# A change to a kernel

A Trainium2 kernel in raw Bass. Each change is traced through the code before it is run; then its result is given, and at the end why.

## The inputs

From the reference program:

~~~python
kernel_name = 'mk_adaln_d1_jaxref_r8_f9d887'
~~~

The reference program's inputs, by name, type and shape:

~~~text
L0_attn_x: float32 [4, 1024, 256]
L0_attn_Wq: float32 [256, 256]
L0_attn_Wk: float32 [256, 64]
L0_attn_Wv: float32 [256, 64]
L0_attn_Wout: float32 [256, 256]
L0_ffn_gate_w: float32 [64, 256]
L0_ffn_gate_bias: float32 [64]
L0_ffn_w1: float32 [64, 64, 256]
L0_ffn_w2: float32 [64, 256, 64]
L0_ffn_shared_up: float32 [256, 256]
L0_ffn_shared_down: float32 [256, 256]
L0_c: float32 [4, 256]
L0_wmod: float32 [256, 1536]
~~~

## The kernel

This version passes the check below. Parts that the changes do not touch are left out, as marked.

~~~python
from contextlib import ExitStack
import numpy as np
import concourse.bass as bass
from concourse import mybir
F32 = mybir.dt.float32
BF16 = mybir.dt.bfloat16
F32R = mybir.dt.float32r
ALU = mybir.AluOpType
ACT = mybir.ActivationFunctionType
AX = mybir.AxisListType
P = 128
B, T, C = 4, 1024, 256
NT = T // P
CK = C // P
NH, NKV, HD = 16, 4, 16
G = NH // NKV
NQK = NH + NKV
QKV = (NH + 2 * NKV) * HD
HALF = HD // 2
PARTS = 6
KS = PARTS * HD
E, NG, TOPG, TOPK = 64, 8, 4, 6
EG = E // NG
EI = 64
SH = 256
RSF = 2.5
TH = 512
NTH = T // TH
TPH = TH // P
NSH = SH // P
NCH = E * EI // P
NQ = NSH + NCH
RING = 4
UNROLL = RING
FREE = 2
MODS = (0, 1, 3, 4)
TURNS = NCH // UNROLL
assert TURNS == NT
STEPS = NTH * NKV * NT
MASKED, SENTINEL, CHOSEN = -3.0e38, -3.2e38, 3.0e38
LN_EPS, RMS_EPS, SUM_EPS = 1e-5, 1e-6, 1e-20
def hold(eng, held, sem, value):
    eng.wait_ge(sem, value)
    eng.sem_inc(held, 1)
class Chain:
    def __init__(self, eng, sem, held, base=0, row=None, per=0):
        self.eng, self.sem, self.held, self.base, self.row, self.per = eng, sem, held, base, row, per
        self.n = 0
    def add(self, ins):
        ins.then_inc(self.sem, 1)
        self.n += 1
    def settle(self, apart=False):
        k = self.base + self.n
        if self.row is not None:
            k = self.row * self.per + k
        if apart:
            hold(self.eng, self.held, self.sem, k)
        else:
            self.eng.wait_ge(self.sem, k)
    def step(self, ins, apart=False):
        self.add(ins)
        self.settle(apart)
NP = NT // 2
ENC_ROW = NTH * NKV - 1 + TPH
NORM_GROUPS = ((0, TPH), (TPH, TPH + 2), (TPH + 2, NT))
NORM_STEPS = (47, 51)
DVE_ROW = 112
POOL_ROW = 3
DVE_TILE = 13
POOL_TILE = 5
PASSES = ((0, 0), (0, 1), (1, 0))
def tile_of(per, n, k=0):
    return n * per + (per + k)
def half_of(q, g):
    return q * NTH + (g + 1 + NTH)
def half_before(q, g):
    return q * NTH + (g + 1)
def adaln_layer(nc, x, cT, wmod, wq, wk, wv, wout, gate_w, gate_bias, w1, w2, up, down, cos, sin,
                eye, before, out):
    wT = nc.dram_tensor("gate_weights_T", [E, T], F32, kind="Internal").ap()
    with ExitStack() as ctx:
        def sb(name, shape, dt=F32):
            return ctx.enter_context(nc.sbuf_tensor(name, shape, dt))
        def sb_under(name, shape, dt=F32):
            with nc.sbuf_tensor(name, shape, dt) as t:
                return t
        def sem(name):
            return ctx.enter_context(nc.semaphore(name))
        psum = ctx.enter_context(nc.psum_tensor("psum", [P, 8, 512], F32))
        ident = sb("ident", [P, P])
        ident_b = sb("ident_b", [P, P], BF16)
        cos_sb, sin_sb = sb("cos_sb", [P, NT, HALF]), sb("sin_sb", [P, NT, HALF])
        before_sb = sb("before_sb", [P, NG, NG])
        bias_sb = sb("bias_sb", [P, E])
        wqkv_parts = sb("wqkv_parts", [P, 2, CK, QKV], F32R)
        wout_sb = sb("wout_sb", [P, NKV, C])
        gate_parts = sb("gate_parts", [P, 2, CK, E], F32R)
        minus_half = sb("minus_half", [P, NT])
        c_sb = sb("c_sb", [P, CK, B])
        silu = sb("silu", [P, CK, B])
        modcol = sb("modcol", [P, len(MODS) * CK, B])
        modrow = sb("modrow", [P, 2, B, C])
        xs = sb("xs", [P, B * NT, C])
# ... lines 104 to 109 left out
        h1_parts = sb("h1_parts", [P, 2, CK, P], F32R)
        ssq = sb("ssq", [P, 2])
        rrms = sb("rrms", [P, 2])
        qk = sb("qk", [P, NQK * HD])
# ... lines 114 to 117 left out
        QT = sb("QT", [KS, NH, T], BF16)
        KT = sb("KT", [KS, NKV, T], BF16)
# ... lines 120 to 136 left out
        VW = E + 2
# ... lines 138 to 145 left out
        wmod_sb = flat[:, 0:CK * 6 * C].rearrange("p (k n) -> p k n", k=CK)
        siluB = flat[:, CK * 6 * C:CK * 6 * C + CK * B * P].rearrange("p (k b n) -> p k b n", k=CK, b=B)
        rowtmp = enc_flat[:, 0:2 * B * C]
        wqkv_full = enc_flat[:, 2 * B * C:2 * B * C + CK * QKV].rearrange("p (k n) -> p k n", k=CK)
        gate_full = enc_flat[:, 2 * B * C + CK * QKV:2 * B * C + CK * (QKV + E)].rearrange("p (k n) -> p k n", k=CK)
# ... lines 151 to 157 left out
        squares = o_den
        exp_T = tmp_all[:, :, :].rearrange("p a t -> p (a t)")[0:E, 0:T].rearrange("p (h t) -> p h t", h=2)
        wT_sb = tmp_all[:, :, :].rearrange("p a t -> p (a t)")[0:E, 0:T]
        x_loaded = sem("x_loaded")
        w_loaded = sem("w_loaded")
        wmod_loaded = sem("wmod_loaded")
        zeros_set = sem("zeros_set")
        dve_chain = sem("dve_chain")
        tile_chain = sem("tile_chain")
        stat_chain = sem("stat_chain")
        pool_chain = sem("pool_chain")
        pool_tile_chain = sem("pool_tile_chain")
        pool_stat_chain = sem("pool_stat_chain")
        held = sem("held")
        held_pool = sem("held_pool")
        held_sp = sem("held_sp")
        held_pe = sem("held_pe")
        consts_set = sem("consts_set")
        silu_exp = sem("silu_exp")
        silu_ready = sem("silu_ready")
        mod_cols = sem("mod_cols")
        mod_rows = sem("mod_rows")
        mod_done = sem("mod_done")
        mods_set = sem("mods_set")
        p_stats = sem("p_stats")
        p_rstd = sem("p_rstd")
# ... lines 184 to 190 left out
        p_rrms = sem("p_rrms")
        p_parts = sem("p_parts")
        p_qrep = sem("p_qrep")
        p_krep = sem("p_krep")
        p_stackT = sem("p_stackT")
        p_copied = sem("p_copied")
# ... lines 197 to 232 left out
        block = ctx.enter_context(nc.Block())
        def rows(eng, row):
            with eng.Fori(0, B - 1) as b:
                row(b, True)
            row(B - 1, False)
        def loads_before(b, i, slot):
            return b * TURNS + i if slot < 2 else b * (TURNS + 1) + i + 1
        @block.sync
        def _(sp):
            sp.dma_start(c_sb[:, :, :], cT.rearrange("(k p) b -> p k b", p=P)).then_inc(wmod_loaded, 16)
            sp.dma_start(wmod_sb, wmod.rearrange("(k p) n -> p k n", p=P)).then_inc(wmod_loaded, 16)
            sp.dma_start(xs[:, 0:NT, :], x[0:T, :].rearrange("(t p) c -> p t c", p=P)).then_inc(x_loaded, 16)
            sp.dma_start(ident[:, :], eye).then_inc(w_loaded, 16)
            sp.dma_start(wqkv_full[:, :, 0:C], wq.rearrange("(k p) n -> p k n", p=P)).then_inc(w_loaded, 16)
            sp.dma_start(wqkv_full[:, :, C:C + 64], wk.rearrange("(k p) n -> p k n", p=P)).then_inc(w_loaded, 16)
            sp.dma_start(wqkv_full[:, :, C + 64:QKV], wv.rearrange("(k p) n -> p k n", p=P)).then_inc(w_loaded, 16)
            sp.dma_start(gate_full, gate_w.rearrange("(k p) e -> p k e", p=P)).then_inc(w_loaded, 16)
            sp.dma_start(cos_sb[:, :, :], cos.rearrange("(t p) f -> p t f", p=P)).then_inc(w_loaded, 16)
            sp.dma_start(sin_sb[:, :, :], sin.rearrange("(t p) f -> p t f", p=P)).then_inc(w_loaded, 16)
            sp.dma_start(before_sb[:, :, :], before.unsqueeze(0).broadcast_to([P, NG, NG])).then_inc(w_loaded, 16)
            sp.dma_start(bias_sb[:, :], gate_bias.unsqueeze(0).broadcast_to([P, E])).then_inc(w_loaded, 16)
            sp.wait_ge(zeros_set, 1)
            wo = wout.rearrange("(k g h) c -> g h k c", k=NKV, g=G)
            for g in range(G):
                sp.dma_start(wout_sb[32 * g:32 * g + HD, :, :], wo[g]).then_inc(w_loaded, 16)
            sp.dma_start(xs[:, NT:B * NT, :], x[T:B * T, :].rearrange("(t p) c -> p t c", p=P)).then_inc(x_loaded, 16)
            def row(b, more):
                hold(sp, held_sp, w2_lo, b * NQ + FREE)
                for q in range(NSH):
                    sp.dma_start(w1_ring[:, q + 2, :, :],
                                 up[:, q * P:(q + 1) * P].rearrange("(k p) n -> p k n", p=P)
                                 ).then_inc(chunk_loaded[q + 2], 16)
                    sp.dma_start(w2_ring[:, q + 2, :], down[q * P:(q + 1) * P, :]).then_inc(chunk_loaded[q + 2], 16)
                hold(sp, held_sp, wT_copied, b + 1)
                sp.dma_start(wT, wT_sb).then_inc(wT_stored, 16)
                hold(sp, held_sp, wT_stored, b * 16 + 16)
                with sp.Fori(0, TURNS) as i:
                    for j in range(UNROLL):
                        hold(sp, held_sp, w2_lo, b * NQ + i * UNROLL + (NSH + j - RING + 1 + FREE))
                        hold(sp, held_sp, weighted, b * (2 * NCH) + i * (2 * UNROLL) + (2 * j + 2))
                        for k in range(2):
                            src = wT[bass.ds(i * 2 * UNROLL + (2 * j + k), 1), :].broadcast_to([EI, T])
                            sp.dma_start(gw_ring[EI * k:EI * k + EI, j, :], src).then_inc(gw_loaded[j], 16)
                        sp.dma_start(w1_ring[:, j, :, :],
                                     w1[:, bass.ds(i * UNROLL * P + j * P, P)].rearrange("(k p) n -> p k n", p=P)
                                     ).then_inc(chunk_loaded[j], 16)
                        sp.dma_start(w2_ring[:, j, :], w2[bass.ds(i * UNROLL * P + j * P, P), :]
                                     ).then_inc(chunk_loaded[j], 16)
                for h in range(2):
                    hold(sp, held_sp, row_done, b * 2 + (h + 1))
                    n = NT // 2
                    sp.dma_start(out[bass.ds(b * T + h * (T // 2), T // 2), :].rearrange("(t p) c -> p t c", p=P),
                                 xs[:, bass.ds(b * NT + h * n, n), :]).then_inc(stored, 16)
            rows(sp, row)
            hold(sp, held_sp, stored, B * 32)
        @block.tensor
        def _(pe):
            def psum_b(k):
                return psum[:, k, :].bitcast(BF16)
            pe.wait_ge(wmod_loaded, 32)
            pe.wait_ge(silu_ready, 1)
            for m, mod in enumerate(MODS):
                for k in range(CK):
                    o = psum[:, 0, (m * CK + k) * B:(m * CK + k + 1) * B]
                    for c in range(CK):
                        mm = pe.matmul(o, wmod_sb[:, c, mod * C + k * P:mod * C + (k + 1) * P], silu[:, c, :],
                                       start=(c == 0), stop=(c == CK - 1))
            mm.then_inc(mod_cols, 1)
            for r, mod in enumerate((2, 5)):
                for b in range(B):
                    o = psum[:, 1 + r * 2 + b // 2, (b % 2) * C:(b % 2 + 1) * C]
                    for c in range(CK):
                        mm = pe.matmul(o, siluB[:, c, b, :], wmod_sb[:, c, mod * C:(mod + 1) * C],
                                       start=(c == 0), stop=(c == CK - 1))
            mm.then_inc(mod_rows, 1)
            pe.wait_ge(w_loaded, 16 * 13)
            pe.wait_ge(consts_set, 1)
            pe.wait_ge(mod_done, 1)
            pe.sem_inc(chunk_used, FREE)
            pe.sem_inc(h_psum, NTH)
            pe.sem_inc(p_xnT, 1)
            pe.sem_inc(p_qkv, 1)
            pe.sem_inc(p_stackT, 3)
            def transpose_x(n):
                pe.wait_ge(p_xn, tile_of(1, n, 1))
                pe.wait_ge(p_mod, tile_of(1, n))
                for k in range(CK):
                    mm = pe.transpose(psum[:, 2, k * P:(k + 1) * P], xn1[:, k * P:(k + 1) * P], ident[:, :])
                mm.then_inc(p_xnT, 1)
            def project(n):
                pe.wait_ge(p_h, tile_of(1, n, 1))
                pe.wait_ge(p_copied, tile_of(3, n))
                for k in range(CK):
                    for a, c in PASSES:
                        mm = pe.matmul(psum[:, 3, 0:QKV], h1_parts[:, a, k, :], wqkv_parts[:, c, k, :],
                                       start=(k == 0 and (a, c) == PASSES[0]),
                                       stop=(k == CK - 1 and (a, c) == PASSES[-1]))
                mm.then_inc(p_qkv, 1)
            def transpose_stack(bank, heads):
                for i, h in enumerate(heads):
                    mm = pe.transpose(psum_b(bank)[0:KS, i * P:(i + 1) * P],
                                      stack[:, h, :, :].rearrange("p a d -> p (a d)"), ident_b[:, :])
                mm.then_inc(p_stackT, 1)
            def transpose_low(n):
                pe.wait_ge(p_parts, tile_of(1, n, 1))
                pe.wait_ge(p_qrep, tile_of(1, n, 1))
                transpose_stack(3, range(0, 8))
            def transpose_high(n, more):
                pe.wait_ge(p_copied, tile_of(3, n, 1))
                transpose_stack(3, range(8, NH))
                pe.wait_ge(p_krep, tile_of(1, n, 1))
                if more:
                    pe.wait_ge(p_mod, tile_of(1, n + 1, 1))
                transpose_stack(2, range(NH, NQK))
            transpose_x(0)
            with pe.Fori(0, NT - 1) as i:
                project(i)
                transpose_x(i + 1)
                transpose_low(i)
                transpose_high(i, True)
            project(NT - 1)
            transpose_low(NT - 1)
            transpose_high(NT - 1, False)
            def row(b, more):
                def logits(st, pair):
                    th, kv, s = st // (NKV * NT), st // NT % NKV, st % NT
                    n = 2 * st + pair
                    if n == 2:
                        pe.wait_ge(bank_read, b * (NT // 2) + 2)
                    if n >= 3:
                        pe.wait_ge(exp_done, b * 2 * STEPS + (n - 2))
                    for k in range(2):
                        mm = pe.matmul(psum[:, 2 * (n % 3) + k, :], KT[:, kv, s * P:(s + 1) * P],
                                       QT[:, kv * G + 2 * pair + k, th * TH:(th + 1) * TH], start=True, stop=True)
                    mm.then_inc(logits_ready, 1)
                def attend(st):
                    kv, s = st // NT % NKV, st % NT
# ... lines 370 to 374 left out
                    for g in range(G):
                        mm = pe.matmul(psum[32 * g:32 * g + 32, 6, :], V1[:, s, kv, :], probs[:, st % 3, g, :],
                                       start=(s == 0), stop=(s == NT - 1))
                    mm.then_inc(pv_done, 1)
                def project_out(i, kvs):
                    bank, col = (7, (i % 2) * C) if i < TPH else (i - TPH, 0)
# ... lines 381 to 506 left out
        def _(act):
            act.wait_ge(wmod_loaded, 32)
            act.activation(silu[:, :, :], c_sb[:, :, :], ACT.Exp, scale=-1.0).then_inc(silu_exp, 1)
            act.sem_inc(p_mod, 1)
            act.sem_inc(p_squares, 2)
# ... lines 512 to 515 left out
            act.sem_inc(hid_hi, NTH)
            def modulate_tile(n):
                act.wait_ge(p_xnT, tile_of(1, n, 1))
                act.wait_ge(p_qkv, tile_of(1, n))
                for k in range(CK):
                    for o in (h1_full[:, k, :], h1_parts[:, 0, k, :]):
                        a = act.activation(o, psum[:, 2, k * P:(k + 1) * P], ACT.Identity,
                                           bias=curmod1[:, k:k + 1], scale=curmod1[:, k + CK:k + CK + 1])
                a.then_inc(p_mod, 1)
            def square(n, i):
                act.wait_ge(p_qkv, tile_of(1, n, 1))
                act.activation(V1[:, bass.ds(i, 1), :, 0:HD].squeeze(1),
                               psum[:, 3, NQK * HD:QKV].rearrange("p (k d) -> p k d", k=NKV),
                               ACT.Copy).then_inc(p_v, 1)
                act.wait_ge(p_squares, tile_of(2, n))
                act.activation(squares[:, 0:NH * HD], psum[:, 3, 0:NH * HD], ACT.Square,
                               accum_out=ssq[:, 0:1]).then_inc(p_squares, 1)
                act.activation(squares[:, NH * HD:NQK * HD], psum[:, 3, NH * HD:NQK * HD], ACT.Square,
                               accum_out=ssq[:, 1:2]).then_inc(p_squares, 1)
            def replicate(n):
                act.wait_ge(p_parts, tile_of(1, n, 1))
                for src, dst in ((0, 1), (0, 3), (5, 2)):
                    a = act.activation(stack[:, 0:NH, dst, :], stack[:, 0:NH, src, :], ACT.Copy)
                a.then_inc(p_qrep, 1)
            def copy_stack(n, k, dst, bank):
                act.wait_ge(p_stackT, tile_of(3, n, k))
                h = dst.shape[1]
                act.activation(dst, psum[:, bank, :].bitcast(BF16)[0:KS, 0:h * P].rearrange("p (h t) -> p h t", h=h),
                               ACT.Copy).then_inc(p_copied, 1)
            def copy_low(n, i):
                copy_stack(n, 1, QT[:, 0:8, bass.ds(i * P, P)], 3)
            def copy_high(n, i):
                copy_stack(n, 2, QT[:, 8:16, bass.ds(i * P, P)], 3)
                copy_stack(n, 3, KT[:, :, bass.ds(i * P, P)], 2)
            modulate_tile(0)
            with act.Fori(0, NT - 1) as i:
                square(i, i)
                modulate_tile(i + 1)
                replicate(i)
                copy_low(i, i)
                copy_high(i, i)
            square(NT - 1, NT - 1)
            replicate(NT - 1)
            copy_low(NT - 1, NT - 1)
            copy_high(NT - 1, NT - 1)
            def row(b, more):
                def modulate_pair(p, bank):
                    act.wait_ge(xnT_ready, b * NP + (p + 1))
                    if p:
                        act.wait_ge(hT_ready, b * NP + min(p, 2))
                    for k in range(CK):
                        a = act.activation(h_full[p][:, k, :], psum[:, bank, 2 * k * P:2 * (k + 1) * P], ACT.Identity,
                                           bias=curmod2[:, k:k + 1], scale=curmod2[:, k + CK:k + CK + 1])
                    a.then_inc(h_modulated, 1)
                def expose(h):
                    act.wait_ge(logit_psum, b * 2 + (h + 1))
                    act.activation(exp_T[:, h, :], psum[0:E, 6 + h, :], ACT.Exp,
                                   scale=-1.0).then_inc(escore, 1)
# ... lines 574 to 649 left out
        def _(pool):
            pool.memset(wout_sb[:, :, :], 0.0).then_inc(zeros_set, 1)
            pool.memset(V1[:, :, :, HD:2 * HD], 1.0)
            pool.memset(minus_half[:, :], -0.5).then_inc(consts_set, 1)
            pool.wait_ge(consts_set, 1)
            pool.sem_inc(p_rstd, 1)
            pool.sem_inc(p_h, 1)
            pool.sem_inc(p_rrms, 1)
            pool.sem_inc(p_krep, 1)
            pool.sem_inc(w2_lo, FREE)
            def rstd_tile(n):
                ch = Chain(pool, pool_stat_chain, held_pool, 0, n, 1)
                hold(pool, held_pool, p_stats, tile_of(1, n, 1))
                ch.step(pool.tensor_scalar(rstd1[:, :], mv1[:, 1:2], LN_EPS, None, ALU.add))
                pool.tensor_tensor(rstd1[:, :], rstd1[:, :], minus_half[:, 0:1], ALU.pow).then_inc(p_rstd, 1)
            def lo_tile(n):
                hold(pool, held_pool, p_mod, tile_of(1, n, 1))
                pool.tensor_tensor(h1_parts[:, 1, :, :], h1_full[:, :, :], h1_parts[:, 0, :, :],
                                   ALU.subtract).then_inc(p_h, 1)
            def rms_tile(n):
                ch = Chain(pool, pool_tile_chain, held_pool, 0, n, POOL_TILE)
                hold(pool, held_pool, p_squares, tile_of(2, n, 2))
                ch.add(pool.tensor_scalar(rrms[:, 0:1], ssq[:, 0:1], 1.0 / (NH * HD), RMS_EPS, ALU.mult, ALU.add))
                ch.step(pool.tensor_scalar(rrms[:, 1:2], ssq[:, 1:2], 1.0 / (NKV * HD), RMS_EPS, ALU.mult, ALU.add))
                ch.step(pool.tensor_tensor(rrms[:, :], rrms[:, :], minus_half[:, 0:2], ALU.pow), apart=True)
                pool.tensor_scalar(rrms[:, 0:1], rrms[:, 0:1], HD ** -0.5, None, ALU.mult).then_inc(p_rrms, 1)
                return ch.n
            def keys_tile(n):
                ch = Chain(pool, pool_tile_chain, held_pool, 3, n, POOL_TILE)
                hold(pool, held_pool, p_parts, tile_of(1, n, 1))
                for src, dst in ((0, 2), (0, 4)):
                    ch.add(pool.tensor_copy(stack[:, NH:NQK, dst, :], stack[:, NH:NQK, src, :]))
                ch.settle(apart=True)
                pool.tensor_copy(stack[:, NH:NQK, 1, :], stack[:, NH:NQK, 5, :]).then_inc(p_krep, 1)
                assert 3 + ch.n == POOL_TILE
            rstd_tile(0)
            lo_tile(0)
            with pool.Fori(0, NT - 1) as i:
                rms_tile(i)
                rstd_tile(i + 1)
                lo_tile(i + 1)
                keys_tile(i)
            rms_tile(NT - 1)
            keys_tile(NT - 1)
            def row(b, more):
                ch = Chain(pool, pool_chain, held_pool, 0, b, POOL_ROW)
                for g, (lo, hi) in enumerate(NORM_GROUPS):
                    hold(pool, held_pool, stats_ready, b * 3 + (g + 1))
                    r = rstd2[:, lo:hi]
                    ch.step(pool.tensor_scalar(r, mv2[:, lo:hi, 1], LN_EPS, None, ALU.add))
                    pool.tensor_tensor(r, r, minus_half[:, lo:hi], ALU.pow).then_inc(rstd_ready, 1)
                assert ch.n == POOL_ROW
                def split_w1(hslot, slot, q):
                    hold(pool, held_pool, w1_hi, q + 1)
                    pool.tensor_tensor(w1_parts[:, 1, hslot, :, :], w1_ring[:, slot, :, :], w1_parts[:, 0, hslot, :, :],
                                       ALU.subtract).then_inc(w1_lo, 1)
                def split_w2(hslot, slot, q):
                    hold(pool, held_pool, w2_hi, q + 1)
                    pool.tensor_tensor(w2_parts[:, 1, hslot, :], w2_ring[:, slot, :], w2_parts[:, 0, hslot, :],
                                       ALU.subtract).then_inc(w2_lo, 1)
                nxt = b * NT + NT
                if more:
                    rstd_tile(nxt)
                split_w1(0, 2, b * NQ)
                split_w1(1, 3, b * NQ + 1)
                split_w2(0, 2, b * NQ)
                if more:
                    lo_tile(nxt)
                split_w2(1, 3, b * NQ + 1)
                split_w1(0, 0, b * NQ + NSH)
                def turn(i, second, first):
                    n = nxt + i
                    for j in range(UNROLL):
                        q = b * NQ + i * UNROLL + (NSH + j)
                        if j < UNROLL - 1 or not (isinstance(i, int) and i == TURNS - 1):
                            split_w1((j + 1) % 2, (j + 1) % RING, q + 1)
                        split_w2(j % 2, j, q)
                        if second and j == 0:
                            rms_tile(n)
                        if first and j == 1:
                            rstd_tile(n + 1)
                        if second and j == 2:
                            keys_tile(n)
                        if first and j == 3:
                            lo_tile(n + 1)
                with pool.Fori(0, TURNS - 1) as i:
                    turn(i, more, more)
                turn(TURNS - 1, more, False)
            rows(pool, row)
        @block.vector
        def _(dve):
# ... lines 741 to 749 left out
            su.step(dve.tensor_scalar(silu[:, :, :], silu[:, :, :], 1.0, None, ALU.add))
            su.step(dve.reciprocal(silu[:, :, :], silu[:, :, :]))
            su.step(dve.tensor_tensor(silu[:, :, :], silu[:, :, :], c_sb[:, :, :], ALU.mult))
            su.add(dve.tensor_copy(siluB.rearrange("p k b n -> p (k b) n"),
                                   silu[:, :, :].rearrange("p k b -> p (k b)").unsqueeze(2).broadcast_to([P, CK * B, P])))
            su.settle()
            dve.sem_inc(silu_ready, 1)
            dve.wait_ge(w_loaded, 16 * 13)
            su.add(dve.tensor_copy(ident_b[:, :], ident[:, :]))
            su.add(dve.tensor_copy(wqkv_parts[:, 0, :, :], wqkv_full))
            su.step(dve.tensor_copy(gate_parts[:, 0, :, :], gate_full))
            su.add(dve.tensor_tensor(wqkv_parts[:, 1, :, :], wqkv_full, wqkv_parts[:, 0, :, :], ALU.subtract))
            su.add(dve.tensor_tensor(gate_parts[:, 1, :, :], gate_full, gate_parts[:, 0, :, :], ALU.subtract))
            dve.wait_ge(mod_cols, 1)
            su.step(dve.tensor_copy(modcol[:, :, :].rearrange("p m b -> p (m b)"), psum[:, 0, 0:len(MODS) * CK * B]))
            for m in (1, 3):
                v = modcol[:, m * CK:(m + 1) * CK, :]
                su.add(dve.tensor_scalar(v, v, 1.0, None, ALU.add))
            dve.wait_ge(mod_rows, 1)
            for r in range(2):
                row = modrow[:, r, :, :].rearrange("p b c -> p (b c)")
                half = rowtmp[:, r * B * C:(r + 1) * B * C]
                for a, n in ((0, half.shape[1] // 2), (1, half.shape[1] // 2)):
                    hs, rs = half[:, a * n:(a + 1) * n], row[:, a * n:(a + 1) * n]
                    g = psum[:, 1 + 2 * r + a, :]
                    su.step(dve.tensor_scalar(hs, g, 0.0, 2.0, ALU.is_ge, ALU.mult))
                    su.step(dve.tensor_scalar(hs, hs, -1.0, None, ALU.add))
                    su.step(dve.tensor_tensor(rs, hs, g, ALU.mult))
                    su.step(dve.scalar_tensor_tensor(out=rs, in0=rs, scalar=0.25, in1=hs, op0=ALU.max, op1=ALU.mult))
            dve_setup = su.n
            dve.sem_inc(mod_done, 1)
            def stats_tile(n, b=None):
                ch = Chain(dve, stat_chain, held, 0, n, 2)
                hold(dve, held, p_xn, tile_of(1, n))
                ch.add(dve.bn_stats(stats1[:, :], xs[:, bass.ds(n, 1), :].squeeze(1)))
                if b is not None:
                    hold(dve, held, p_mod, tile_of(1, n))
                    dve.tensor_copy(curmod1[:, :], modcol[:, 0:2 * CK, bass.ds(b, 1)].squeeze(2)).then_inc(mods_set, 1)
                ch.settle(apart=True)
                ch.step(dve.bn_aggr(mv1[:, :], stats1[:, :]))
                if b is not None:
                    dve.wait_ge(mods_set, b + 1)
                dve.sem_inc(p_stats, 1)
            def normalise_tile(n):
                dve.wait_ge(p_rstd, tile_of(1, n, 1))
                dve.wait_ge(p_xnT, tile_of(1, n))
                dve.tensor_scalar(xn1[:, :], xs[:, bass.ds(n, 1), :].squeeze(1), mv1[:, 0:1], rstd1[:, 0:1],
                                  ALU.subtract, ALU.mult).then_inc(p_xn, 1)
            def rotate_tile(n, i):
                ch = Chain(dve, tile_chain, held, 0, n, DVE_TILE)
                dve.wait_ge(p_rrms, tile_of(1, n, 1))
                ch.add(dve.tensor_scalar(qk[:, 0:NH * HD], psum[:, 3, 0:NH * HD], rrms[:, 0:1], None, ALU.mult))
                ch.step(dve.tensor_scalar(qk[:, NH * HD:NQK * HD], psum[:, 3, NH * HD:NQK * HD], rrms[:, 1:2], None,
                                          ALU.mult))
                v = qk[:, :].rearrange("p (h d) -> p h d", h=NQK)
                cs = cos_sb[:, bass.ds(i, 1), :].broadcast_to([P, NQK, HALF])
                sn = sin_sb[:, bass.ds(i, 1), :].broadcast_to([P, NQK, HALF])
                for r, (part, tab) in enumerate(((0, cs), (1, sn), (1, cs), (0, sn))):
                    ch.add(dve.tensor_tensor(rope[r][:, :, :], v[:, :, part * HALF:(part + 1) * HALF], tab, ALU.mult))
                return ch
            def split_tile(n):
                ch = Chain(dve, tile_chain, held, 6, n, DVE_TILE)
                ch.settle()
                ch.add(dve.tensor_tensor(rot[:, :, 0:HALF], rope[0][:, :, :], rope[1][:, :, :], ALU.subtract))
                ch.step(dve.tensor_tensor(rot[:, :, HALF:HD], rope[2][:, :, :], rope[3][:, :, :], ALU.add))
                dve.wait_ge(p_stackT, tile_of(3, n))
                ch.step(dve.tensor_copy(stack[:, :, 0, :], rot[:, :, :]))
                ch.step(dve.tensor_tensor(rest[:, :, :], rot[:, :, :], stack[:, :, 0, :], ALU.subtract))
                ch.step(dve.tensor_copy(stack[:, :, 5, :], rest[:, :, :]))
                ch.add(dve.tensor_tensor(stack[:, 0:NH, 4, :], rest[:, 0:NH, :], stack[:, 0:NH, 5, :], ALU.subtract))
                ch.step(dve.tensor_tensor(stack[:, NH:NQK, 3, :], rest[:, NH:NQK, :], stack[:, NH:NQK, 5, :],
                                          ALU.subtract))
                dve.sem_inc(p_parts, 1)
                assert 6 + ch.n == DVE_TILE
            dve.wait_ge(x_loaded, 32)
            stats_tile(0, 0)
            normalise_tile(0)
            with dve.Fori(0, NT - 1) as i:
                rotate_tile(i, i)
                stats_tile(i + 1)
                normalise_tile(i + 1)
                split_tile(i)
            rotate_tile(NT - 1, NT - 1)
            split_tile(NT - 1)
            def row(b, more):
                ch = Chain(dve, dve_chain, held, dve_setup, b, DVE_ROW)
                def xrow(i):
                    return xs[:, bass.ds(b * NT + i, 1), :].squeeze(1)
                def divide(u):
# ... lines 839 to 844 left out
                    for a in range(0, TH, w):
                        ch.step(dve.reciprocal(o_den[:, a:a + w], o_den[:, a:a + w]))
                        dve.tensor_tensor(encT[:, kv, th * TH + a:th * TH + a + w], o_sb[:, u % 2, a:a + w],
                                          o_den[:, a:a + w], ALU.mult).then_inc(enc_ready, 1)
                def add_out(i):
                    bank, col = (7, (i % 2) * C) if i < TPH else (i - TPH, 0)
                    dve.wait_ge(y_psum, b * NT + (i + 1))
                    dve.tensor_tensor(gated_y[:, i % 2, :], psum[:, bank, col:col + C],
                                      modrow[:, 0, bass.ds(b, 1), :].squeeze(1), ALU.mult).then_inc(y_read, 1)
                    dve.wait_ge(y_read, b * NT + (i + 1))
                    ch.add(dve.tensor_tensor(xrow(i), xrow(i), gated_y[:, i % 2, :], ALU.add))
                def norm_stats(lo, hi):
                    ch.settle(apart=True)
                    for i in range(lo, hi):
# ... lines 859 to 1023 left out
def kernel(L0_attn_x, L0_attn_Wq, L0_attn_Wk, L0_attn_Wv, L0_attn_Wout, L0_ffn_gate_w, L0_ffn_gate_bias,
# ... lines 1025 to 1027 left out
    cos, sin = _rotary_tables()
# ... lines 1029 to 1045 left out
    args = [nc.dram_tensor(k, v.shape, mybir.dt.from_np(v.dtype), kind="ExternalInput").ap()
            for k, v in arrays.items()]
    args.append(nc.dram_tensor("out", (B * T, C), F32, kind="ExternalOutput").ap())
# ... lines 1049 to 1052 left out
~~~

## The check

Each version is built for the chip and then run in the instruction-level simulator with its race detector on. The run must end, and the outputs must be finite and agree with the reference within bounds. A version can fail by a data race, a semaphore race, a deadlock, NaN or inf, wrong values, a read of memory that it has not written, or a refusal by the build. The simulator fills memory that was never written with NaN and refuses most reads of bytes that still belong to an earlier tile.

## Change 1, to the kernel above

~~~diff
--- before.py
+++ after.py
@@ -67,7 +67,9 @@
 DVE_ROW = 112
 POOL_ROW = 3
 DVE_TILE = 13
-POOL_TILE = 5
+POOL_RMS, POOL_KEYS = 3, 2
+EARLY = 2 * C
+QKV_BANKS = (3, 4)
 PASSES = ((0, 0), (0, 1), (1, 0))
 def tile_of(per, n, k=0):
     return n * per + (per + k)
@@ -161,12 +163,15 @@
         x_loaded = sem("x_loaded")
         w_loaded = sem("w_loaded")
         wmod_loaded = sem("wmod_loaded")
+        wmod_rest_loaded = sem("wmod_rest_loaded")
+        qkv_w_loaded = sem("qkv_w_loaded")
         zeros_set = sem("zeros_set")
         dve_chain = sem("dve_chain")
         tile_chain = sem("tile_chain")
         stat_chain = sem("stat_chain")
         pool_chain = sem("pool_chain")
-        pool_tile_chain = sem("pool_tile_chain")
+        pool_rms_chain = sem("pool_rms_chain")
+        pool_keys_chain = sem("pool_keys_chain")
         pool_stat_chain = sem("pool_stat_chain")
         held = sem("held")
         held_pool = sem("held_pool")
@@ -177,7 +182,10 @@
         silu_ready = sem("silu_ready")
         mod_cols = sem("mod_cols")
         mod_rows = sem("mod_rows")
-        mod_done = sem("mod_done")
+        mod_rows_copied = sem("mod_rows_copied")
+        mod_cols_copied = sem("mod_cols_copied")
+        siluB_ready = sem("siluB_ready")
+        qkv_w_split = sem("qkv_w_split")
         mods_set = sem("mods_set")
         p_stats = sem("p_stats")
         p_rstd = sem("p_rstd")
@@ -239,16 +247,18 @@
             return b * TURNS + i if slot < 2 else b * (TURNS + 1) + i + 1
         @block.sync
         def _(sp):
+            wm = wmod.rearrange("(k p) n -> p k n", p=P)
             sp.dma_start(c_sb[:, :, :], cT.rearrange("(k p) b -> p k b", p=P)).then_inc(wmod_loaded, 16)
-            sp.dma_start(wmod_sb, wmod.rearrange("(k p) n -> p k n", p=P)).then_inc(wmod_loaded, 16)
             sp.dma_start(xs[:, 0:NT, :], x[0:T, :].rearrange("(t p) c -> p t c", p=P)).then_inc(x_loaded, 16)
-            sp.dma_start(ident[:, :], eye).then_inc(w_loaded, 16)
-            sp.dma_start(wqkv_full[:, :, 0:C], wq.rearrange("(k p) n -> p k n", p=P)).then_inc(w_loaded, 16)
-            sp.dma_start(wqkv_full[:, :, C:C + 64], wk.rearrange("(k p) n -> p k n", p=P)).then_inc(w_loaded, 16)
-            sp.dma_start(wqkv_full[:, :, C + 64:QKV], wv.rearrange("(k p) n -> p k n", p=P)).then_inc(w_loaded, 16)
-            sp.dma_start(gate_full, gate_w.rearrange("(k p) e -> p k e", p=P)).then_inc(w_loaded, 16)
+            sp.dma_start(wmod_sb[:, :, 0:EARLY], wm[:, :, 0:EARLY]).then_inc(wmod_loaded, 16)
+            sp.dma_start(ident[:, :], eye).then_inc(qkv_w_loaded, 16)
+            sp.dma_start(wqkv_full[:, :, 0:C], wq.rearrange("(k p) n -> p k n", p=P)).then_inc(qkv_w_loaded, 16)
+            sp.dma_start(wqkv_full[:, :, C:C + 64], wk.rearrange("(k p) n -> p k n", p=P)).then_inc(qkv_w_loaded, 16)
+            sp.dma_start(wqkv_full[:, :, C + 64:QKV], wv.rearrange("(k p) n -> p k n", p=P)).then_inc(qkv_w_loaded, 16)
             sp.dma_start(cos_sb[:, :, :], cos.rearrange("(t p) f -> p t f", p=P)).then_inc(w_loaded, 16)
             sp.dma_start(sin_sb[:, :, :], sin.rearrange("(t p) f -> p t f", p=P)).then_inc(w_loaded, 16)
+            sp.dma_start(wmod_sb[:, :, EARLY:6 * C], wm[:, :, EARLY:6 * C]).then_inc(wmod_rest_loaded, 16)
+            sp.dma_start(gate_full, gate_w.rearrange("(k p) e -> p k e", p=P)).then_inc(w_loaded, 16)
             sp.dma_start(before_sb[:, :, :], before.unsqueeze(0).broadcast_to([P, NG, NG])).then_inc(w_loaded, 16)
             sp.dma_start(bias_sb[:, :], gate_bias.unsqueeze(0).broadcast_to([P, E])).then_inc(w_loaded, 16)
             sp.wait_ge(zeros_set, 1)
@@ -289,25 +299,25 @@
         def _(pe):
             def psum_b(k):
                 return psum[:, k, :].bitcast(BF16)
-            pe.wait_ge(wmod_loaded, 32)
-            pe.wait_ge(silu_ready, 1)
-            for m, mod in enumerate(MODS):
-                for k in range(CK):
-                    o = psum[:, 0, (m * CK + k) * B:(m * CK + k + 1) * B]
-                    for c in range(CK):
-                        mm = pe.matmul(o, wmod_sb[:, c, mod * C + k * P:mod * C + (k + 1) * P], silu[:, c, :],
-                                       start=(c == 0), stop=(c == CK - 1))
-            mm.then_inc(mod_cols, 1)
-            for r, mod in enumerate((2, 5)):
+            def mod_columns(mods):
+                for m in mods:
+                    for k in range(CK):
+                        o = psum[:, 0, (m * CK + k) * B:(m * CK + k + 1) * B]
+                        for c in range(CK):
+                            lo = MODS[m] * C + k * P
+                            mm = pe.matmul(o, wmod_sb[:, c, lo:lo + P], silu[:, c, :],
+                                           start=(c == 0), stop=(c == CK - 1))
+                mm.then_inc(mod_cols, 1)
+            def mod_gate(r, mod):
                 for b in range(B):
-                    o = psum[:, 1 + r * 2 + b // 2, (b % 2) * C:(b % 2 + 1) * C]
+                    o = psum[:, b // 2, (b % 2) * C:(b % 2 + 1) * C]
                     for c in range(CK):
                         mm = pe.matmul(o, siluB[:, c, b, :], wmod_sb[:, c, mod * C:(mod + 1) * C],
                                        start=(c == 0), stop=(c == CK - 1))
-            mm.then_inc(mod_rows, 1)
-            pe.wait_ge(w_loaded, 16 * 13)
-            pe.wait_ge(consts_set, 1)
-            pe.wait_ge(mod_done, 1)
+                mm.then_inc(mod_rows, 1)
+            pe.wait_ge(wmod_loaded, 32)
+            pe.wait_ge(silu_ready, 1)
+            mod_columns((0, 1))
             pe.sem_inc(chunk_used, FREE)
             pe.sem_inc(h_psum, NTH)
             pe.sem_inc(p_xnT, 1)
@@ -320,11 +330,13 @@
                     mm = pe.transpose(psum[:, 2, k * P:(k + 1) * P], xn1[:, k * P:(k + 1) * P], ident[:, :])
                 mm.then_inc(p_xnT, 1)
             def project(n):
+                pe.wait_ge(p_copied, tile_of(3, n))
+                project_into(n, 3)
+            def project_into(n, bank):
                 pe.wait_ge(p_h, tile_of(1, n, 1))
-                pe.wait_ge(p_copied, tile_of(3, n))
                 for k in range(CK):
                     for a, c in PASSES:
-                        mm = pe.matmul(psum[:, 3, 0:QKV], h1_parts[:, a, k, :], wqkv_parts[:, c, k, :],
+                        mm = pe.matmul(psum[:, bank, 0:QKV], h1_parts[:, a, k, :], wqkv_parts[:, c, k, :],
                                        start=(k == 0 and (a, c) == PASSES[0]),
                                        stop=(k == CK - 1 and (a, c) == PASSES[-1]))
                 mm.then_inc(p_qkv, 1)
@@ -333,10 +345,10 @@
                     mm = pe.transpose(psum_b(bank)[0:KS, i * P:(i + 1) * P],
                                       stack[:, h, :, :].rearrange("p a d -> p (a d)"), ident_b[:, :])
                 mm.then_inc(p_stackT, 1)
-            def transpose_low(n):
+            def transpose_low(n, bank=3):
                 pe.wait_ge(p_parts, tile_of(1, n, 1))
                 pe.wait_ge(p_qrep, tile_of(1, n, 1))
-                transpose_stack(3, range(0, 8))
+                transpose_stack(bank, range(0, 8))
             def transpose_high(n, more):
                 pe.wait_ge(p_copied, tile_of(3, n, 1))
                 transpose_stack(3, range(8, NH))
@@ -344,15 +356,35 @@
                 if more:
                     pe.wait_ge(p_mod, tile_of(1, n + 1, 1))
                 transpose_stack(2, range(NH, NQK))
+            def project_ahead(n):
+                if n >= 2:
+                    pe.wait_ge(p_parts, tile_of(1, n - 1))
+                project_into(n, QKV_BANKS[n % 2])
+            pe.wait_ge(qkv_w_loaded, 64)
             transpose_x(0)
-            with pe.Fori(0, NT - 1) as i:
-                project(i)
-                transpose_x(i + 1)
-                transpose_low(i)
-                transpose_high(i, True)
-            project(NT - 1)
-            transpose_low(NT - 1)
-            transpose_high(NT - 1, False)
+            pe.wait_ge(qkv_w_split, 1)
+            project_ahead(0)
+            transpose_x(1)
+            for i in range(NT):
+                if i + 1 < NT:
+                    project_ahead(i + 1)
+                if i == 0:
+                    pe.wait_ge(wmod_rest_loaded, 16)
+                    mod_columns((2, 3))
+                    pe.wait_ge(siluB_ready, 1)
+                    pe.wait_ge(mod_cols_copied, 2)
+                    mod_gate(0, 2)
+                if i == 2:
+                    pe.wait_ge(mod_rows_copied, 1)
+                    mod_gate(1, 5)
+                if i + 2 < NT:
+                    transpose_x(i + 2)
+                pe.wait_ge(p_copied, tile_of(3, i))
+                transpose_low(i, 5)
+                transpose_stack(6, range(8, NH))
+                pe.wait_ge(p_krep, tile_of(1, i, 1))
+                transpose_stack(7, range(NH, NQK))
+            pe.wait_ge(w_loaded, 16 * 9)
             def row(b, more):
                 def logits(st, pair):
                     th, kv, s = st // (NKV * NT), st // NT % NKV, st % NT
@@ -522,15 +554,16 @@
                         a = act.activation(o, psum[:, 2, k * P:(k + 1) * P], ACT.Identity,
                                            bias=curmod1[:, k:k + 1], scale=curmod1[:, k + CK:k + CK + 1])
                 a.then_inc(p_mod, 1)
-            def square(n, i):
+            def square(n, i, bank=3):
                 act.wait_ge(p_qkv, tile_of(1, n, 1))
                 act.activation(V1[:, bass.ds(i, 1), :, 0:HD].squeeze(1),
-                               psum[:, 3, NQK * HD:QKV].rearrange("p (k d) -> p k d", k=NKV),
+                               psum[:, bank, NQK * HD:QKV].rearrange("p (k d) -> p k d", k=NKV),
                                ACT.Copy).then_inc(p_v, 1)
                 act.wait_ge(p_squares, tile_of(2, n))
-                act.activation(squares[:, 0:NH * HD], psum[:, 3, 0:NH * HD], ACT.Square,
+                act.wait_ge(p_rrms, tile_of(1, n))
+                act.activation(squares[:, 0:NH * HD], psum[:, bank, 0:NH * HD], ACT.Square,
                                accum_out=ssq[:, 0:1]).then_inc(p_squares, 1)
-                act.activation(squares[:, NH * HD:NQK * HD], psum[:, 3, NH * HD:NQK * HD], ACT.Square,
+                act.activation(squares[:, NH * HD:NQK * HD], psum[:, bank, NH * HD:NQK * HD], ACT.Square,
                                accum_out=ssq[:, 1:2]).then_inc(p_squares, 1)
             def replicate(n):
                 act.wait_ge(p_parts, tile_of(1, n, 1))
@@ -547,17 +580,28 @@
             def copy_high(n, i):
                 copy_stack(n, 2, QT[:, 8:16, bass.ds(i * P, P)], 3)
                 copy_stack(n, 3, KT[:, :, bass.ds(i * P, P)], 2)
+            def copy_gate(r):
+                act.wait_ge(mod_rows, r + 1)
+                for h in range(2):
+                    a = act.activation(modrow[:, r, 2 * h:2 * h + 2, :],
+                                       psum[:, h, :].rearrange("p (b c) -> p b c", b=2), ACT.Copy)
+                a.then_inc(mod_rows_copied, 1)
             modulate_tile(0)
-            with act.Fori(0, NT - 1) as i:
-                square(i, i)
-                modulate_tile(i + 1)
+            square(0, 0, QKV_BANKS[0])
+            modulate_tile(1)
+            for i in range(NT):
+                if i + 1 < NT:
+                    square(i + 1, i + 1, QKV_BANKS[(i + 1) % 2])
+                if i == 0:
+                    copy_gate(0)
+                if i == 2:
+                    copy_gate(1)
+                if i + 2 < NT:
+                    modulate_tile(i + 2)
                 replicate(i)
-                copy_low(i, i)
-                copy_high(i, i)
-            square(NT - 1, NT - 1)
-            replicate(NT - 1)
-            copy_low(NT - 1, NT - 1)
-            copy_high(NT - 1, NT - 1)
+                copy_stack(i, 1, QT[:, 0:8, i * P:(i + 1) * P], 5)
+                copy_stack(i, 2, QT[:, 8:16, i * P:(i + 1) * P], 6)
+                copy_stack(i, 3, KT[:, :, i * P:(i + 1) * P], 7)
             def row(b, more):
                 def modulate_pair(p, bank):
                     act.wait_ge(xnT_ready, b * NP + (p + 1))
@@ -666,31 +710,37 @@
                 hold(pool, held_pool, p_mod, tile_of(1, n, 1))
                 pool.tensor_tensor(h1_parts[:, 1, :, :], h1_full[:, :, :], h1_parts[:, 0, :, :],
                                    ALU.subtract).then_inc(p_h, 1)
-            def rms_tile(n):
-                ch = Chain(pool, pool_tile_chain, held_pool, 0, n, POOL_TILE)
+            def rms_tile(n, ahead=False):
+                ch = Chain(pool, pool_rms_chain, held_pool, 0, n, POOL_RMS)
                 hold(pool, held_pool, p_squares, tile_of(2, n, 2))
+                if ahead:
+                    hold(pool, held_pool, tile_chain, (n - 1) * DVE_TILE + 2)
                 ch.add(pool.tensor_scalar(rrms[:, 0:1], ssq[:, 0:1], 1.0 / (NH * HD), RMS_EPS, ALU.mult, ALU.add))
                 ch.step(pool.tensor_scalar(rrms[:, 1:2], ssq[:, 1:2], 1.0 / (NKV * HD), RMS_EPS, ALU.mult, ALU.add))
                 ch.step(pool.tensor_tensor(rrms[:, :], rrms[:, :], minus_half[:, 0:2], ALU.pow), apart=True)
                 pool.tensor_scalar(rrms[:, 0:1], rrms[:, 0:1], HD ** -0.5, None, ALU.mult).then_inc(p_rrms, 1)
-                return ch.n
+                assert ch.n == POOL_RMS
             def keys_tile(n):
-                ch = Chain(pool, pool_tile_chain, held_pool, 3, n, POOL_TILE)
+                ch = Chain(pool, pool_keys_chain, held_pool, 0, n, POOL_KEYS)
                 hold(pool, held_pool, p_parts, tile_of(1, n, 1))
                 for src, dst in ((0, 2), (0, 4)):
                     ch.add(pool.tensor_copy(stack[:, NH:NQK, dst, :], stack[:, NH:NQK, src, :]))
                 ch.settle(apart=True)
                 pool.tensor_copy(stack[:, NH:NQK, 1, :], stack[:, NH:NQK, 5, :]).then_inc(p_krep, 1)
-                assert 3 + ch.n == POOL_TILE
+                assert ch.n == POOL_KEYS
             rstd_tile(0)
             lo_tile(0)
-            with pool.Fori(0, NT - 1) as i:
-                rms_tile(i)
-                rstd_tile(i + 1)
-                lo_tile(i + 1)
+            rstd_tile(1)
+            rms_tile(0)
+            lo_tile(1)
+            for i in range(NT):
+                if i + 2 < NT:
+                    rstd_tile(i + 2)
+                if i + 1 < NT:
+                    rms_tile(i + 1, True)
+                if i + 2 < NT:
+                    lo_tile(i + 2)
                 keys_tile(i)
-            rms_tile(NT - 1)
-            keys_tile(NT - 1)
             def row(b, more):
                 ch = Chain(pool, pool_chain, held_pool, 0, b, POOL_ROW)
                 for g, (lo, hi) in enumerate(NORM_GROUPS):
@@ -750,34 +800,15 @@
             su.step(dve.tensor_scalar(silu[:, :, :], silu[:, :, :], 1.0, None, ALU.add))
             su.step(dve.reciprocal(silu[:, :, :], silu[:, :, :]))
             su.step(dve.tensor_tensor(silu[:, :, :], silu[:, :, :], c_sb[:, :, :], ALU.mult))
-            su.add(dve.tensor_copy(siluB.rearrange("p k b n -> p (k b) n"),
-                                   silu[:, :, :].rearrange("p k b -> p (k b)").unsqueeze(2).broadcast_to([P, CK * B, P])))
             su.settle()
             dve.sem_inc(silu_ready, 1)
-            dve.wait_ge(w_loaded, 16 * 13)
-            su.add(dve.tensor_copy(ident_b[:, :], ident[:, :]))
-            su.add(dve.tensor_copy(wqkv_parts[:, 0, :, :], wqkv_full))
-            su.step(dve.tensor_copy(gate_parts[:, 0, :, :], gate_full))
-            su.add(dve.tensor_tensor(wqkv_parts[:, 1, :, :], wqkv_full, wqkv_parts[:, 0, :, :], ALU.subtract))
-            su.add(dve.tensor_tensor(gate_parts[:, 1, :, :], gate_full, gate_parts[:, 0, :, :], ALU.subtract))
-            dve.wait_ge(mod_cols, 1)
-            su.step(dve.tensor_copy(modcol[:, :, :].rearrange("p m b -> p (m b)"), psum[:, 0, 0:len(MODS) * CK * B]))
-            for m in (1, 3):
-                v = modcol[:, m * CK:(m + 1) * CK, :]
-                su.add(dve.tensor_scalar(v, v, 1.0, None, ALU.add))
-            dve.wait_ge(mod_rows, 1)
-            for r in range(2):
-                row = modrow[:, r, :, :].rearrange("p b c -> p (b c)")
-                half = rowtmp[:, r * B * C:(r + 1) * B * C]
-                for a, n in ((0, half.shape[1] // 2), (1, half.shape[1] // 2)):
-                    hs, rs = half[:, a * n:(a + 1) * n], row[:, a * n:(a + 1) * n]
-                    g = psum[:, 1 + 2 * r + a, :]
-                    su.step(dve.tensor_scalar(hs, g, 0.0, 2.0, ALU.is_ge, ALU.mult))
-                    su.step(dve.tensor_scalar(hs, hs, -1.0, None, ALU.add))
-                    su.step(dve.tensor_tensor(rs, hs, g, ALU.mult))
-                    su.step(dve.scalar_tensor_tensor(out=rs, in0=rs, scalar=0.25, in1=hs, op0=ALU.max, op1=ALU.mult))
-            dve_setup = su.n
-            dve.sem_inc(mod_done, 1)
+            def take_columns(mods, which):
+                dve.wait_ge(mod_cols, which)
+                lo, hi = mods[0] * CK * B, (mods[-1] + 1) * CK * B
+                su.step(dve.tensor_copy(modcol[:, :, :].rearrange("p m b -> p (m b)")[:, lo:hi], psum[:, 0, lo:hi]))
+                dve.sem_inc(mod_cols_copied, 1)
+                v = modcol[:, mods[1] * CK:(mods[1] + 1) * CK, :]
+                su.step(dve.tensor_scalar(v, v, 1.0, None, ALU.add))
             def stats_tile(n, b=None):
                 ch = Chain(dve, stat_chain, held, 0, n, 2)
                 hold(dve, held, p_xn, tile_of(1, n))
@@ -821,16 +852,40 @@
                                           ALU.subtract))
                 dve.sem_inc(p_parts, 1)
                 assert 6 + ch.n == DVE_TILE
+            take_columns((0, 1), 1)
+            dve.wait_ge(x_loaded, 16)
+            stats_tile(0, 0)
+            dve.wait_ge(qkv_w_loaded, 64)
+            su.step(dve.tensor_copy(wqkv_parts[:, 0, :, :], wqkv_full))
+            normalise_tile(0)
+            su.add(dve.tensor_tensor(wqkv_parts[:, 1, :, :], wqkv_full, wqkv_parts[:, 0, :, :], ALU.subtract))
+            su.add(dve.tensor_copy(ident_b[:, :], ident[:, :]))
+            su.settle()
+            dve.sem_inc(qkv_w_split, 1)
+            stats_tile(1)
+            normalise_tile(1)
+            su.step(dve.tensor_copy(siluB.rearrange("p k b n -> p (k b) n"),
+                                    silu[:, :, :].rearrange("p k b -> p (k b)").unsqueeze(2).broadcast_to([P, CK * B, P])))
+            dve.sem_inc(siluB_ready, 1)
+            dve.wait_ge(w_loaded, 16 * 2)
+            take_columns((2, 3), 2)
+            for i in range(NT):
+                if i + 2 < NT:
+                    stats_tile(i + 2)
+                    normalise_tile(i + 2)
+                rotate_tile(i, i)
+                split_tile(i)
+            dve.wait_ge(mod_rows_copied, 2)
+            g = modrow[:, :, :, :].rearrange("p r b c -> p (r b c)")
+            su.step(dve.tensor_scalar(rowtmp, g, 0.0, 2.0, ALU.is_ge, ALU.mult))
+            su.step(dve.tensor_scalar(rowtmp, rowtmp, -1.0, None, ALU.add))
+            su.step(dve.tensor_tensor(g, rowtmp, g, ALU.mult))
+            su.step(dve.scalar_tensor_tensor(out=g, in0=g, scalar=0.25, in1=rowtmp, op0=ALU.max, op1=ALU.mult))
+            dve.wait_ge(w_loaded, 16 * 9)
+            su.step(dve.tensor_copy(gate_parts[:, 0, :, :], gate_full))
+            su.step(dve.tensor_tensor(gate_parts[:, 1, :, :], gate_full, gate_parts[:, 0, :, :], ALU.subtract))
             dve.wait_ge(x_loaded, 32)
-            stats_tile(0, 0)
-            normalise_tile(0)
-            with dve.Fori(0, NT - 1) as i:
-                rotate_tile(i, i)
-                stats_tile(i + 1)
-                normalise_tile(i + 1)
-                split_tile(i)
-            rotate_tile(NT - 1, NT - 1)
-            split_tile(NT - 1)
+            dve_setup = su.n
             def row(b, more):
                 ch = Chain(dve, dve_chain, held, dve_setup, b, DVE_ROW)
                 def xrow(i):
~~~

### Trace

1. The diff in order.
   - Constants: `POOL_TILE` splits into `POOL_RMS, POOL_KEYS = 3, 2`; `EARLY = 512`, `QKV_BANKS = (3, 4)`.
   - Semaphores: new `wmod_rest_loaded`, `qkv_w_loaded`, two pool chains, `mod_rows_copied`, `mod_cols_copied`, `siluB_ready`, `qkv_w_split`; `mod_done` goes.
   - SP: `wmod` loads in two pieces; ident, wq, wk, wv move to `qkv_w_loaded`; cos, sin, gate, before, bias and four wout loads stay on `w_loaded`.
   - PE: modulation matmuls use banks 0 and 1 and are partly deferred; projections alternate banks 3 and 4; stack transposes use 5, 6, 7.
   - ACT: `square` gains a `p_rrms` wait; `copy_gate` fills `modrow`; the prologue is unrolled.
   - Pool: `rms_tile(ahead)` waits on `tile_chain`; order changes.
   - DVE: setup is spread through the prologue; waits become `x_loaded` 16, `w_loaded` 32, later 144 and 32.

2. Load totals. `qkv_w_loaded` gets ident, wq, wk, wv: 4 × 16 = 64, the value waited for. `w_loaded` gets 5 + 4 = 9 loads: 144, matching `16 * 9`. `wmod_loaded` gets c and the early piece: 32. `wmod_rest_loaded` gets 16. Columns 0 to 511 are exactly mods 0 and 1. Every full-count wait is right.

3. Do the tile buffers keep one owner? `project_ahead(n)` for n=2 waits `p_parts >= 2`. `tile_of(1, 0, 1)` is 2 after tile 0's split, so bank 3's DVE readers are finished; their `p_rrms` dependency covers ACT's squares. For n=7 the wait is 7, which is tile 5's split, and bank 4 is free. `modulate_tile(n+1)` waits for projection n before overwriting `h1_parts`; `transpose_x(n)` waits `p_mod` n+1, the modulation of tile n-1, before reusing bank 2. These agree.

4. Is `rrms` overwritten early? `rms_tile(1, True)` waits `tile_chain >= 2`; tile 0's two `rotate_tile` scalings increment 1 and 2, and `ch.step` waits before the four rope multiplies. Tile 7 waits 6 × 13 + 2 = 80. `ssq` is protected by `p_rrms >= n+1`, the end of pool's tile n-1. Separate pool chains count 3n and 2n, so running rms ahead of keys does not mix counts.

5. Can the unrolled loops cycle? In trip 0, PE projects 1 (needs `lo_tile(1)`, before pool's loop). DVE sends siluB, then waits `mod_cols` 2; PE issues those columns after `wmod_rest_loaded`, which depends on nobody. PE's `mod_cols_copied >= 2` then follows. ACT's `copy_gate(0)` follows `mod_gate(0)`. In trip i, DVE normalises i+2 (needs `transpose_x(i+1)`, PE trip i-1), then rotates i (needs rms i, pool trip i-1, which needs rotate i-1). Split i needs `p_stackT` 3i+3, the stacks of i-1. At i=7 only rotate, split, transposes and copies remain. No cycle is visible.

6. PSUM in the deferred work. Columns for mods 2 and 3 go to bank 0 after DVE's first copy, ordered through `p_xn` and `transpose_x(0)`. `mod_gate(0, 2)` waits `mod_cols_copied` 2 and `mod_gate(1, 5)` waits `mod_rows_copied` 1. Banks 5, 6, 7 are rewritten only after `p_copied >= 3i+3`. The first row's banks follow tile 7, but the waits that guard `QT` and the banks there are partly left out, so nothing is concluded.

7. Removed waits. PE no longer waits `consts_set`; pool waits for it before `sem_inc(p_h, 1)`, and PE meets `p_h`, so `V1` ones are ordered. `mod_done` covered `modrow`; it is now finished by DVE itself before its own rows. The new sign formula on `modrow` computes |g|, max with 0.25, times sign, the same arithmetic over 2048 elements in `rowtmp`. `rowtmp` ends where `wqkv_full` starts, so `gate_full` is intact. Whether `flat` aliases something used in the prologue is left out.

8. Does `dve.wait_ge(x_loaded, 16)` name one load? SP issues `xs[:, 0:NT, :]` with +16, and later `xs[:, NT:B * NT, :]` also with +16 on `x_loaded`. Between them SP waits only `zeros_set >= 1`, a pool memset; nothing makes it wait for the first load to land. The removed code waited 32, where which DMA supplied which increments did not matter. At 16 it does. The Trainium skill's DMA page states that a transfer's participating engines each post +1 independently, that completion is not FIFO per issuing engine, and that two in-flight DMAs on one semaphore can satisfy a threshold before the first has fully landed.

9. Does `dve.wait_ge(w_loaded, 16 * 2)` fare better? cos and sin are issued first on it, but gate, before and bias are issued without any wait on them, on the same semaphore. The value 32 can be assembled from 12 + 12 + 8 of three loads. `rotate_tile(0, 0)` then reads `cos_sb` and `sin_sb`. Could another wait make the count definite? The DVE has not waited for `wmod_rest_loaded` here, and the loads on `qkv_w_loaded` are issued before cos and sin. The count stays ambiguous.

10. Does anything order the second `x_loaded` increment after the DVE's wait? SP's path to it has `zeros_set` only, which pool posts at its first instruction, independent of DVE. The second increment is unordered against the wait at 16, on every schedule.

11. Weighing: tile ownership, pool chains, PSUM turns and progress hold on the printed lines. Of the two partial-count waits, the one on `w_loaded` does not. The `x_loaded` one is met first, then `w_loaded`; the fault is a wait that different increments can meet. The kernel is expected to fail as a semaphore race; the remaining doubt is whether the detector treats one queue's loads as ordered.

Verdict before the run: it fails with a semaphore race (chance of passing: 13 in 100).

### Result

The version failed with a semaphore race.

~~~text
SemaphoreRace: DVE (I-6480) waits for semaphore $101 w_loaded >= 32, which can be met by SP (I-59) (incremented it to 16), SP (I-60) (incremented it to 32) and also by SP (I-68) (incremented it to 128), SP (I-69) (incremented it to 144): on hardware the wait may pass after either.
~~~

## Trying a fix

Step 9 found this fault: the wait for `w_loaded` >= 32 means `cos` and `sin` (I-59, I-60), but later loads such as I-68 and I-69 share the semaphore. Step 8 names a partial count on `x_loaded` too. Each partial count needs a semaphore of its own, and the totals adjusted.

~~~diff
--- before.py
+++ after.py
@@ -162,4 +162,6 @@
         wT_sb = tmp_all[:, :, :].rearrange("p a t -> p (a t)")[0:E, 0:T]
         x_loaded = sem("x_loaded")
+        x_rest_loaded = sem("x_rest_loaded")
+        tables_loaded = sem("tables_loaded")
         w_loaded = sem("w_loaded")
         wmod_loaded = sem("wmod_loaded")
@@ -256,6 +258,6 @@
             sp.dma_start(wqkv_full[:, :, C:C + 64], wk.rearrange("(k p) n -> p k n", p=P)).then_inc(qkv_w_loaded, 16)
             sp.dma_start(wqkv_full[:, :, C + 64:QKV], wv.rearrange("(k p) n -> p k n", p=P)).then_inc(qkv_w_loaded, 16)
-            sp.dma_start(cos_sb[:, :, :], cos.rearrange("(t p) f -> p t f", p=P)).then_inc(w_loaded, 16)
-            sp.dma_start(sin_sb[:, :, :], sin.rearrange("(t p) f -> p t f", p=P)).then_inc(w_loaded, 16)
+            sp.dma_start(cos_sb[:, :, :], cos.rearrange("(t p) f -> p t f", p=P)).then_inc(tables_loaded, 16)
+            sp.dma_start(sin_sb[:, :, :], sin.rearrange("(t p) f -> p t f", p=P)).then_inc(tables_loaded, 16)
             sp.dma_start(wmod_sb[:, :, EARLY:6 * C], wm[:, :, EARLY:6 * C]).then_inc(wmod_rest_loaded, 16)
             sp.dma_start(gate_full, gate_w.rearrange("(k p) e -> p k e", p=P)).then_inc(w_loaded, 16)
@@ -266,5 +268,5 @@
             for g in range(G):
                 sp.dma_start(wout_sb[32 * g:32 * g + HD, :, :], wo[g]).then_inc(w_loaded, 16)
-            sp.dma_start(xs[:, NT:B * NT, :], x[T:B * T, :].rearrange("(t p) c -> p t c", p=P)).then_inc(x_loaded, 16)
+            sp.dma_start(xs[:, NT:B * NT, :], x[T:B * T, :].rearrange("(t p) c -> p t c", p=P)).then_inc(x_rest_loaded, 16)
             def row(b, more):
                 hold(sp, held_sp, w2_lo, b * NQ + FREE)
@@ -385,5 +387,5 @@
                 pe.wait_ge(p_krep, tile_of(1, i, 1))
                 transpose_stack(7, range(NH, NQK))
-            pe.wait_ge(w_loaded, 16 * 9)
+            pe.wait_ge(w_loaded, 16 * 7)
             def row(b, more):
                 def logits(st, pair):
@@ -868,5 +870,5 @@
                                     silu[:, :, :].rearrange("p k b -> p (k b)").unsqueeze(2).broadcast_to([P, CK * B, P])))
             dve.sem_inc(siluB_ready, 1)
-            dve.wait_ge(w_loaded, 16 * 2)
+            dve.wait_ge(tables_loaded, 16 * 2)
             take_columns((2, 3), 2)
             for i in range(NT):
@@ -882,8 +884,8 @@
             su.step(dve.tensor_tensor(g, rowtmp, g, ALU.mult))
             su.step(dve.scalar_tensor_tensor(out=g, in0=g, scalar=0.25, in1=rowtmp, op0=ALU.max, op1=ALU.mult))
-            dve.wait_ge(w_loaded, 16 * 9)
+            dve.wait_ge(w_loaded, 16 * 7)
             su.step(dve.tensor_copy(gate_parts[:, 0, :, :], gate_full))
             su.step(dve.tensor_tensor(gate_parts[:, 1, :, :], gate_full, gate_parts[:, 0, :, :], ALU.subtract))
-            dve.wait_ge(x_loaded, 32)
+            dve.wait_ge(x_rest_loaded, 16)
             dve_setup = su.n
             def row(b, more):
~~~

`tables_loaded` receives exactly 32, `x_loaded` and `x_rest_loaded` 16 each, and `w_loaded` the remaining seven loads, 112. Every printed wait on them now takes the full total, so no other load can meet it. The risks are a left-out wait that counts the old totals, which would deadlock, and a second fault in the unrolled prologue or at the first row's PSUM banks that this message hid. The printed orderings look sound. Chance of passing: 77 in 100.

The patched version failed with a data race.

~~~text
PsumBankConflict: PSUM bank conflict (core 0): DVE READ(psum) and the earlier PE WRITE(psum) both use PSUM bank 3, partitions 0-31, and nothing orders them: the earlier instruction is PE instruction #67 and engine DVE is only synchronized with PE instructions through #42. Two engines may not access one 2048-byte PSUM bank within the same 32-partition quadrant at the same time, reads included and whether or not their bytes overlap (here partitions 0-127 on PE and 0-127 on DVE): the bank is one single-ported RAM per partition and the hardware does not arbitrate. On trn2 the NEFF runs to completion and NRT reports TRAINIUM_NC_ERROR_TYPE_PSUM_COLLISION (NRT_EXEC_COMPLETED_WITH_ERR, code 1004), a colliding read can return corrupted data and a colliding Activation or DVE write is mostly dropped; measured for every pairing of a PE write, an Activation read or write and a DVE read or write in one block, clean across quadrants and across banks. Order the two with a semaphore wait, or put them on different banks. (neuron-cc's scheduler fences such pairs, in a pass concourse does not run; Tile 
~~~

### A second try, on top of the first

The first fault is gone and another that it hid now shows; the first cause stands. `project_ahead` alternates banks 3 and 4 and `square` received a bank, but `rotate_tile` still reads `psum[:, 3, ...]`. Counting the PE's matmuls and transposes, `transpose_x(2)` ends at #42 and `project_ahead(2)` is #63 to #68. In trip 1 `normalise_tile(3)` waits for `transpose_x(2)`, hence #42; then `rotate_tile(1, 1)` reads bank 3 while #67 of projection 2 writes it. Tile 1 lies in bank 4, so the values would be wrong too. The change's alternation set this off, and step 3 assumed readers that followed it. The repair must hand `rotate_tile` the projection's bank in both scalings; a wait alone would leave the wrong data. The default 3 keeps other callers, whose `project` still writes bank 3.

~~~diff
--- before.py
+++ after.py
@@ -829,9 +829,9 @@
                 dve.tensor_scalar(xn1[:, :], xs[:, bass.ds(n, 1), :].squeeze(1), mv1[:, 0:1], rstd1[:, 0:1],
                                   ALU.subtract, ALU.mult).then_inc(p_xn, 1)
-            def rotate_tile(n, i):
+            def rotate_tile(n, i, bank=3):
                 ch = Chain(dve, tile_chain, held, 0, n, DVE_TILE)
                 dve.wait_ge(p_rrms, tile_of(1, n, 1))
-                ch.add(dve.tensor_scalar(qk[:, 0:NH * HD], psum[:, 3, 0:NH * HD], rrms[:, 0:1], None, ALU.mult))
-                ch.step(dve.tensor_scalar(qk[:, NH * HD:NQK * HD], psum[:, 3, NH * HD:NQK * HD], rrms[:, 1:2], None,
+                ch.add(dve.tensor_scalar(qk[:, 0:NH * HD], psum[:, bank, 0:NH * HD], rrms[:, 0:1], None, ALU.mult))
+                ch.step(dve.tensor_scalar(qk[:, NH * HD:NQK * HD], psum[:, bank, NH * HD:NQK * HD], rrms[:, 1:2], None,
                                           ALU.mult))
                 v = qk[:, :].rearrange("p (h d) -> p h d", h=NQK)
@@ -876,5 +876,5 @@
                     stats_tile(i + 2)
                     normalise_tile(i + 2)
-                rotate_tile(i, i)
+                rotate_tile(i, i, QKV_BANKS[i % 2])
                 split_tile(i)
             dve.wait_ge(mod_rows_copied, 2)
~~~

Tile i is now scaled from the bank it was projected into. `p_rrms` orders that read after the projection through `p_squares` and `p_qkv`, and the `p_parts` wait in `project_ahead` keeps the bank until tile i is split. No count changes. Remaining risk lies in left-out lines: what `flat` shares bytes with now that `wmod_sb` and `siluB` live longer, and the first row's use of the banks. The printed orderings look complete. Chance of passing: 78 in 100.

The patched version passed the check.

The run confirms that both reported faults are gone and that the printed check passes; the patched version was not run on a chip. The patch cures them: every load count is a full total again, and odd tiles are read from bank 4. It gives up no part of the change. The `x_loaded` split was not tested alone. The first forecast's "The printed orderings look sound" was false: nothing ordered projection 2 after `rotate_tile(1, 1)`. That other callers go with `project` and bank 3 rests on left-out lines. The first try's "Each partial count needs a semaphore of its own" is stricter than the rule: ordering the other loads after the wait, or after the loads that it counts, would also serve.

## Why change 1 failed

For a wait for a count, an increment that it did not mean is safe when ordered after the wait, or after the increments that it counted. The last `wout_sb` loads are ordered after neither: SP issues them behind `zeros_set` alone. That engines post their shares separately comes from the Trainium skill's DMA page. Before the change `w_loaded, 16 * 13` and `x_loaded, 32` were full totals, which no partial mixture reaches.

The second fault has its own rule: two engines may not access one PSUM bank in the same quadrant at once, and a reader must use the bank that its producer wrote. Before the change one fixed bank 3 served `project`, `square` and `rotate_tile`, and the `p_copied` wait in `project` held the next projection back until the tile's stack was copied out.

The trace in hindsight. The verdict before the run was right. Step 9 decided it, with the reported wait and a correct sum.

Step 3 is false where it says "so bank 3's DVE readers are finished". `rotate_tile(1, 1)` was still such a reader. Projection 2 waits for `p_h` and for tile 0's split, neither of which follows it. Step 11 repeats this where it says that "tile ownership" and "PSUM turns" hold on the printed lines. The second run showed this fault; the patched version lacks it.

Step 11's "The `x_loaded` one is met first" holds for DVE's program order, but the reported wait is on `w_loaded`. Why `x_loaded` was not named is unsettled, and so is why the gate, before and bias loads were not. The patched version has neither partial count.

The result settles step 11's doubt this far: the detector does not take the last loads on `w_loaded` as ordered after cos and sin merely because SP issues them later. Steps 6 and 7 left aliasing and later row waits to unseen lines.

To carry over. When a change lowers a wait on a load semaphore from the full total to a partial count, check that every other load on the same semaphore is ordered after that wait, or after the loads that it counts. When a producer starts alternating PSUM banks, check every reader for the old fixed bank.
